# A change to a kernel

A Trainium2 kernel in Tile. Each change is traced through the code before it is run; then its result is given, and at the end why.

## The inputs

From the reference program:

~~~python
kernel_name = 'mk_gnn_preln_d2_gnn_r8_3f8e70'
~~~

The reference program's inputs, by name, type and shape:

~~~text
x: float32 [12500, 64]
src: int32 [212500]
dst: int32 [212500]
edge_attr_64: float32 [212500, 64]
L0_gnn_Wl: float32 [3, 64, 64]
L0_gnn_Wr: float32 [3, 64, 64]
L0_gnn_b: float32 [3, 64]
L1_gnn_W0: float32 [128, 64]
L1_gnn_b0: float32 [64]
L1_gnn_W1: float32 [64, 64]
L1_gnn_b1: float32 [64]
L1_gnn_W2: float32 [64, 64]
L1_gnn_b2: float32 [64]
~~~

## The kernel

This version passes the check below. Parts that the changes do not touch are left out, as marked.

~~~python
import heapq
from contextlib import ExitStack
from itertools import islice
import concourse.bass as bass
import concourse.tile as tile
from concourse import mybir
from concourse._compat import with_exitstack
from concourse.bass import ds
from concourse.masks import make_identity
F32 = mybir.dt.float32
I32 = mybir.dt.int32
BF16 = mybir.dt.bfloat16
# ... lines 13 to 26 left out
P = 128
D = 64
# ... lines 29 to 35 left out
WD = 5
FAR = 1 << 23
EK = 19
GB = 24
# ... lines 40 to 72 left out
):
    nc = tc.nc
    NB, T, EP = sz.nb, sz.t, sz.ep
    NL = Wl.shape[0]
    assert NB % 2 == 0
    HP = NB // 2
    CW = 2 * (-(-HP * WD // 2))
    NG = -(-NB // 4)
    assert EP - sz.e >= EK and CW <= 256 and GB % 4 == 0
    dense_groups = [(j, min(4, NB - j)) for j in range(GB, NB, 4)]
# ... lines 83 to 91 left out
    with tc.manual_schedule(engines={DVE, POOL}):
# ... lines 93 to 109 left out
        nc.vector.tensor_scalar(share, pid, float(EK), None, op0=ALU.mult)
        before = const.tile([P, NG], F32, name="before")
        halves = const.tile([P, WD + 1], F32, name="halves")
        mask4 = const.tile([P, 4], F32, name="mask4")
        start4 = const.tile([P, 4], F32, name="start4")
        sel = const.tile([P, WD, P], BF16, name="sel")
        with tc.tile_pool(name="setup", bufs=1) as s:
# ... lines 117 to 130 left out
            nc.vector.scalar_tensor_tensor(begin, q, float(WD), late, op0=ALU.mult, op1=ALU.subtract)
# ... lines 132 to 137 left out
            nc.vector.tensor_scalar(size, a, -1.0, float(WD), op0=ALU.mult, op1=ALU.add)
            first = s.tile([P, 1], F32, name="first")
            nc.vector.scalar_tensor_tensor(first, quarter, float(P), begin, op0=ALU.mult, op1=ALU.add)
            ng = iota(s, "ng", NG, 4 * P)
            nc.vector.tensor_scalar(node0, ng, first[:, :1], None, op0=ALU.add)
            nc.vector.tensor_scalar(before, node0, -1.0, 0.5, op0=ALU.mult, op1=ALU.add)
            ih = iota(s, "ih", WD + 1, 1)
# ... lines 145 to 149 left out
            for d in range(WD):
# ... lines 151 to 163 left out
    b1c = const.tile([D, 1], F32, name="b1c")
    b2r = const.tile([P, 1, D], F32, name="b2r")
    def load_weights():
        nc.sync.dma_start(wl2[:D], Wl.rearrange("l k d -> k l d"))
        nc.sync.dma_start(wl2[D:], Wl.rearrange("l k d -> k l d"))
        nc.sync.dma_start(wr1[:D], Wr.rearrange("l k d -> k l d"))
        nc.sync.dma_start(wr1[D : D + 1], bl.rearrange("(o l) d -> o l d", o=1))
        nc.sync.dma_start(w0, W0)
        nc.sync.dma_start(w1, W1)
        nc.sync.dma_start(w2, W2)
        nc.sync.dma_start(b0c, b0.rearrange("(d o) -> d o", o=1))
        nc.sync.dma_start(b1c, b1.rearrange("(d o) -> d o", o=1))
        nc.sync.dma_start(b2r[:, 0, :], b2.rearrange("(o d) -> o d", o=1).to_broadcast([P, D]))
    begins = const.tile([P, NG], F32, name="begins")
    cnt = const.tile([P, NG * 4], F32, name="cnt")
    inv = const.tile([P, NG * 4], F32, name="inv")
    inv_u = const.tile([P, NG * 4], F32, name="inv_u")
    twins = const.tile([P, NG, 4], F32, name="twins")
    nc.vector.memset(twins, 0.0)
    mine = const.tile([P, NG * 4], I32, name="mine")
    rows_of = const.tile([P, GB, EK], I32, name="rows_of")
    place = const.tile([P, GB, EK, 2], BF16, name="place")
    hts = [const.tile([D + 1, 4, P], F32, name=f"ht{i}") for i in range(2)]
    for t in hts:
        nc.gpsimd.memset(t[D : D + 1], 1.0)
    mat = [
        dram.tile([P, 2, HP, 2 * P], U16, name=f"mat{i}") for i in range(len(dense_groups))
    ]
    h_d = [dram.tile([P, NB, 3 * D], BF16, name=f"h_d{i}") for i in range(NL)]
    h_rows = [t.rearrange("p a c -> (p a) c") for t in h_d]
    def normed(pool, xb, n, bufs=None):
        m = pool.tile([P, n], F32, name="ln_m", bufs=bufs)
        nc.vector.tensor_reduce(m, xb, axis=AX.X, op=ALU.add)
        nc.vector.tensor_scalar(m, m, -1.0 / D, None, op0=ALU.mult)
        c = pool.tile([P, n, D], F32, name="ln_c", bufs=bufs)
        nc.vector.tensor_tensor(c, xb, m[:, :, None].to_broadcast([P, n, D]), op=ALU.add)
        sq = pool.tile([P, n, D], F32, name="ln_sq", bufs=bufs)
        nc.scalar.activation(sq, c, AF.Square)
        v = pool.tile([P, n], F32, name="ln_v", bufs=bufs)
        nc.vector.tensor_reduce(v, sq, axis=AX.X, op=ALU.add)
        nc.scalar.activation(v, v, AF.Sqrt, bias=eps_t, scale=1.0 / D)
        nc.vector.reciprocal(v, v)
        nc.vector.tensor_tensor(c, c, v[:, :, None].to_broadcast([P, n, D]), op=ALU.mult)
        return c
    def relu_steps(pool, o, to, bufs=2, last=nc.vector):
        n = o.shape[1]
        box = {}
        def rest():
            box["r"] = pool.tile([P, n, D], F32, name="rest", bufs=bufs)
            nc.vector.scalar_tensor_tensor(
                box["r"], o, 0.0, to[:, :, :D], op0=ALU.max, op1=ALU.subtract
            )
        return [
            lambda: nc.scalar.activation(to[:, :, :D], o, AF.Relu),
            rest,
            lambda: nc.scalar.copy(to[:, :, D : 2 * D], box["r"]),
            lambda: last.tensor_tensor(
                to[:, :, 2 * D :], box["r"], to[:, :, D : 2 * D], op=ALU.subtract
            ),
        ]
    class Carved:
        def __init__(self, t, bufs):
            self.t = t.rearrange("p a h n -> p (a h n)")
            self.bufs, self.at, self.places, self.uses = bufs, 0, {}, {}
        def tile(self, shape, dtype, name, bufs=None):
            size = 1
            for k in shape[1:]:
                size *= k
            if name not in self.places:
                self.places[name] = self.at
                self.at += self.bufs * size
            k = self.uses[name] = self.uses.get(name, -1) + 1
            o = self.places[name] + k % self.bufs * size
            t = self.t[: shape[0], o : o + size]
            return t if len(shape) == 2 else t.rearrange("p (a d) -> p a d", d=shape[2])
    HC = 7
    assert HP % HC == 0
    RING = HP // HC
    TURN = 2 * HC * (-(-RING // 2))
    class Weave:
# ... lines 244 to 249 stand in the diff
        def even(self, pos, fn):
            self.seq += 1
            heapq.heappush(self.evens, (pos * 1.5, self.seq, fn))
        def step(self, n):
            self.slots += n
            while self.evens and self.evens[0][0] <= self.slots:
                heapq.heappop(self.evens)[2]()
        def narrow(self, pos, sub, fn):
            self.seq += 1
            heapq.heappush(self.narrows, (sub, pos, self.seq, fn))
# ... lines 260 to 270 stand in the diff
                    due = [f for f in self.narrows if f[0] <= i and f[1] <= self.w]
                    for f in sorted(due):
# ... lines 273 to 278 stand in the diff
                while self.narrows:
                    heapq.heappop(self.narrows)[3]()
                if self.wides:
                    heapq.heappop(self.wides)[2]()
    def onehot(pool, codes, k0, k1, most=H1):
        n = k1 - k0
        t = pool.tile([P, most, P], BF16, name="own")
        nc.vector.tensor_tensor(
            t[:, :n].rearrange("p k (c t) -> p k c t", t=2),
            iota_l.rearrange("p (c t) -> p c t", t=2)[:, None].to_broadcast([P, n, D, 2]),
            codes[:, k0:k1, None, :].to_broadcast([P, n, D, 2]),
            op=ALU.is_equal,
        )
        return t
    HALVES = ((0, H1), (H1, EK))
    CUTS = [(k, min(k + QE, EK)) for k in range(0, EK, QE)]
    NC = len(CUTS)
    NGOT = 10
    psd = ctx.enter_context(tc.tile_pool(name="ps_dense", bufs=1, space=PSUM))
    psc = ctx.enter_context(tc.tile_pool(name="ps_conv", bufs=1, space=PSUM))
    psg = ctx.enter_context(tc.tile_pool(name="ps_got", bufs=1, space=PSUM))
    conv = ctx.enter_context(tc.tile_pool(name="conv", bufs=2))
    gots = ctx.enter_context(tc.tile_pool(name="got", bufs=NGOT))
    owns = ctx.enter_context(tc.tile_pool(name="own", bufs=2))
    class Layer:
        def __init__(self, l, rows, done, gap=0, kept=(conv, 2)):
            self.l, self.rows, self.done, self.gap, self.kept = l, rows, done, gap, kept
            self.psd, self.psc, self.psg = psd, psc, psg
            self.pool, self.got, self.own = conv, gots, owns
            self.weave = Weave()
            self.turns = 0
            self.fetched, self.owned = {}, {}
        def later(self, fns):
            for k, f in enumerate(fns):
                if self.gap:
                    self.weave.wide(self.weave.w + 2 + k * self.gap, f)
                else:
                    f()
        def hand_over(self, to):
            w = self.weave
            assert not w.evens
            for pos, _, f in sorted(w.wides, key=lambda a: a[:2]):
                to.weave.wide(pos - w.w, f)
            for sub, pos, _, f in sorted(w.narrows, key=lambda a: a[:3]):
                to.weave.narrow(pos - w.w, sub, f)
            self.weave, self.gap = to.weave, 0
        def group(self, at, j0, n):
            rows, c = self.rows, n * P
            box = {}
            def whole():
                p1 = self.psd.tile([P, 4 * P], F32, name="p1")[:, :c]
                for i in range(NB):
                    nc.tensor.matmul(
                        p1, rows[:, i, : 2 * D], at(i), start=i == 0, stop=i == NB - 1
                    )
                    yield
                box["e"] = self.pool.tile([P, 4 * P], F32, name="e1", bufs=1)[:, :c]
                nc.scalar.copy(box["e"], p1)
            def half():
                p2 = self.psd.tile([P, 4 * P], F32, name="p2")[:, :c]
                for i in range(NB):
                    h = slice(D * (i % 2), D * (i % 2) + D)
                    nc.tensor.matmul(
                        p2[h], rows[:, i, 2 * D :], at(i), start=i < 2, stop=i >= NB - 2
                    )
                    yield
                def add():
                    nc.vector.tensor_tensor(box["e"], box["e"], p2, op=ALU.add)
                self.later([add])
            w = self.weave
            w.narrow(w.w, 12, lambda: box.setdefault("ht", self.turn(j0, n)))
            w.run(whole(), half())
            w.wide(w.w + 5, lambda: self.mix(box["e"], box["ht"], j0, n, inv))
        def turn(self, j0, n):
            ht = hts[self.turns % 2]
            self.turns += 1
            pt = self.psc.tile([D, 4, P], F32, name="pt")
            for k in range(n):
                for i in range(3):
                    nc.tensor.matmul(
                        pt[:, k, :], self.rows[:, j0 + k, D * i : D * i + D], identb,
                        start=i == 0, stop=i == 2,
                    )
            nc.scalar.copy(ht[:D, :n, :], pt[:, :n, :])
            return ht
        def mix(self, agg, ht, j0, n, scale):
            l, rows = self.l, agg.shape[0]
            po = self.psc.tile([P, 2, 4, D], F32, name="po")
            for k in range(n):
                nc.tensor.matmul(
                    po[:, 0, k, :], agg[:, k * P : (k + 1) * P], wl2[:rows, l, :],
                    start=True, stop=True,
                )
                nc.tensor.matmul(
                    po[:, 1, k, :], ht[:, k, :], wr1[:, l, :], start=True, stop=True
                )
            pool, bufs = self.kept
            o = pool.tile([P, 4, D], F32, name="o", bufs=bufs)[:, :n, :]
            def scaled():
                nc.vector.tensor_tensor(
                    o, po[:, 0, :n, :], scale[:, j0 : j0 + n, None].to_broadcast([P, n, D]),
                    op=ALU.mult,
                )
                nc.vector.tensor_tensor(o, o, po[:, 1, :n, :], op=ALU.add)
            self.later([scaled] + self.done(o, j0, n))
        def fetch(self, i):
            if i >= EK * GB:
                return
            b, k = divmod(i, EK)
            t = self.got.tile([P, 3 * D], BF16, name="got")
            nc.gpsimd.indirect_dma_start(
                out=t, out_offset=None, in_=h_rows[self.l],
                in_offset=bass.IndirectOffsetOnAxis(ap=rows_of[:, b, k : k + 1], axis=0),
            )
            self.fetched[i] = t
        def mark(self, b, c):
            if c == NC:
                b, c = b + 1, 0
            if b < GB:
                t, k0 = onehot(self.own, place[:, b], *CUTS[c], QE), CUTS[c][0]
                for k in range(*CUTS[c]):
                    self.owned[b * EK + k] = t[:, k - k0, :]
        def fetch_first(self):
            for i in range(NGOT):
                self.fetch(i)
        def use(self, i):
            b, k = divmod(i, EK)
            if i == 0:
                self.mark(0, 0)
            if i % (2 * EK) == 0:
                self.pg = self.psg.tile([P, 2, 3 * D], F32, name="pg")
            if i % (4 * EK) == 0:
# ... lines 411 to 419 stand in the diff
                return
            nc.vector.tensor_reduce(
                self.ga[:, b % 4, :],
                self.pg[:, b % 2, :].rearrange("p (i d) -> p d i", i=3), axis=AX.X, op=ALU.add,
            )
            if b % 4 == 3:
                ga, j0, w = self.ga, b - 3, self.weave
                box = {}
                def sums():
                    pt = self.psc.tile([D, 4, P], F32, name="pt")
                    for k in range(4):
                        nc.tensor.transpose(pt[:, k, :], ga[:, k, :], ident)
                    box["agg"] = self.pool.tile([D, 4 * P], F32, name="gat", bufs=1)
                    nc.scalar.copy(box["agg"], pt.rearrange("p k n -> p (k n)"))
                def own_rows():
                    ht = self.turn(j0, 4)
                    w.wide(w.w + 9, lambda: self.mix(box["agg"], ht, j0, 4, inv_u))
                w.narrow(w.w + 1, 40, sums)
                w.narrow(w.w + 1, 68, own_rows)
    def first_of(at):
        return nc.values_load(
            at, engines=[SP], min_val=0, max_val=EP - EK * P,
            skip_runtime_bounds_check_because="it is clamped, and is not under 0",
        )
    def in_block(table, at0):
# ... lines 445 to 451 stand in the diff
    TW = 4 * P
    TT = EP // TW
    def rows_of_m(m):
        flat = m.rearrange("p a h n -> p (a h n)").bitcast(BF16)
        return flat[:, : NB * 3 * D].rearrange("p (a c) -> p a c", c=3 * D)
    rows_p = ctx.enter_context(tc.tile_pool(name="rows", bufs=1))
    m1_p = ctx.enter_context(tc.tile_pool(name="mats1", bufs=1))
    M = [P, 2, HP, 2 * P]
    with ExitStack() as s:
        rows0 = rows_p.tile([P, NB, 3 * D], BF16, name="rows")
        rows1 = []
        def done0(o, j0, n):
            if rows1:
                t = rows1[0][:, j0 : j0 + n, :]
            else:
                t = out0.tile([P, 4, 3 * D], BF16, name="out0")[:, :n, :]
            steps = relu_steps(layer.pool, o, t)
            return steps + [lambda: nc.sync.dma_start(h_d[1][:, j0 : j0 + n, :], t)]
        layer = Layer(0, rows0, done0, gap=6)
        heads = s.enter_context(tc.tile_pool(name="heads", bufs=1)).tile([P, TT], I16, name="heads")
        out0 = s.enter_context(tc.tile_pool(name="out0", bufs=2))
        idx = s.enter_context(tc.tile_pool(name="idx", bufs=1))
        ps_b = s.enter_context(tc.tile_pool(name="ps_build", bufs=3, space=PSUM))
        hot = s.enter_context(tc.tile_pool(name="hot", bufs=3))
        m0_p = s.enter_context(tc.tile_pool(name="mats0", bufs=1))
        tiles_d = dst[:EP, :].rearrange("(t e) o -> t (e o)", e=TW)
        def gather(to, table, at):
            nc.gpsimd.indirect_dma_start(
                out=to, out_offset=None, in_=table,
                in_offset=bass.IndirectOffsetOnAxis(ap=at, axis=0),
            )
        def index(j, box):
            n0 = node0[:, j : j + 1]
            at = begins[:, j : j + 1]
            own = 32 * min(4, NB - 4 * j)
            tile = lambda name, n, dtype=F32, bufs=2: idx.tile([P, n], dtype, name=name, bufs=bufs)
            def over(t, bias, n, dtype, name, to):
                nc.scalar.activation(
                    tile(name, TW, dtype, 1)[:, :n], t, AF.Sign, bias=bias, scale=1.0, accum_out=to
                )
            def tiles():
                box["s"] = tile("tile_s", 1)
                over(heads, before[:, j : j + 1], TT, I8, "signs", box["s"])
            def ends():
                box["tile"] = tile("tile_of", 1)
                nc.vector.tensor_scalar(
                    box["tile"], box["s"], -0.5, 1.0 - TT / 2, op0=ALU.mult, op1=ALU.max
                )
                tile_i = tile("tile_i", 1, I32)
                nc.vector.tensor_scalar(tile_i, box["tile"], TT / 2 - 1.0, None, op0=ALU.add)
                box["ends"] = tile("ends", TW, I32, 1)
                gather(box["ends"], tiles_d, tile_i[:, :1])
            def inside():
                box["in"] = tile("in_tile", 1)
                over(box["ends"], before[:, j : j + 1], TW, I8, "signs", box["in"])
            def edges():
                s = box["in"]
                nc.vector.tensor_scalar(
                    s, s, -0.5, TW / 2 + TW * (TT / 2 - 1.0), op0=ALU.mult, op1=ALU.add
                )
                nc.vector.scalar_tensor_tensor(
                    at, box["tile"], float(TW), s, op0=ALU.mult, op1=ALU.add
                )
                at_i = tile("at_i", 1, I32)
                nc.vector.tensor_scalar(at_i, at, float(EP - P), None, op0=ALU.min)
                box["to"], box["of"] = tile("to", P, I32), tile("of", P, I32)
                gather(box["to"], dst, at_i[:, :1])
                gather(box["of"], src, at_i[:, :1])
            def places():
                box["pos"], box["code"] = tile("pos", P), tile("code", P)
                pos, code = box["pos"], box["code"]
                nc.vector.tensor_scalar(pos, box["to"], n0, 7.0, op0=ALU.subtract, op1=ALU.min)
                nc.vector.scalar_tensor_tensor(
                    code, pos, float(1 << 14), box["of"], op0=ALU.mult, op1=ALU.add
                )
                behind = tile("junk", P, bufs=1)
                nc.vector.scalar_tensor_tensor(
                    behind, pos, size[:, :1], far, op0=ALU.is_ge, op1=ALU.mult
                )
                nc.vector.tensor_tensor(code, code, behind, op=ALU.max)
            def counts(d):
                if d == 0:
                    box["have"] = tile("have", WD + 1)
# ... lines 535 to 537 left out
            def alike():
# ... lines 539 to 545 left out
                have = tile("twice", WD)
                nc.vector.tensor_tensor(
                    have, box["have"][:, :WD], box["have"][:, 1:], op=ALU.subtract
                )
                box["by4"] = idx.tile([P, WD, 4], BF16, name="by4", bufs=2)
                nc.vector.tensor_tensor(
                    box["by4"], have[:, :, None].to_broadcast([P, WD, 4]),
                    mask4[:, None, :].to_broadcast([P, WD, 4]), op=ALU.mult,
                )
                box["first"] = tile("first", 4)
                nc.vector.tensor_scalar(box["first"], start4, at, None, op0=ALU.mult)
            return (
                [(0, tiles), (7, ends), (29, inside), (36, edges), (64, places)]
                + [(74 + 2 * d, lambda d=d: counts(d)) for d in range(WD + 1)]
                + [(91, alike)]
            )
        def by_block(j, box):
            four = slice(4 * j, 4 * j + 4)
            def sums():
                pi = box["pi"] = ps_b.tile([P, 2, 256], F32, name="pb")
                for d in range(WD):
                    nc.tensor.matmul(
                        pi[:, 0, :4], sel[:, d, :], box["by4"][:, d, :],
                        start=d == 0, stop=d == WD - 1,
                    )
                nc.tensor.matmul(pi[:, 0, 4:8], ones, box["first"], start=True, stop=True)
            def kept():
                pi = box["pi"]
                nc.vector.tensor_copy(cnt[:, four], pi[:, 0, :4])
                nc.vector.tensor_scalar(
                    mine[:, four], pi[:, 0, 4:8], share[:, :1], float(EP - EK),
# ... lines 577 to 582 left out
        def by_edge(j, box, then):
# ... lines 584 to 592 left out
            def cut():
# ... lines 594 to 603 left out
                nc.vector.tensor_scalar(weight, twice(b), 255.0, 1.0, op0=ALU.mult, op1=ALU.add)
                a = idx.tile([P, P], I32, name="a")
                b = idx.tile([P, P], I32, name="b")
                nc.vector.tensor_scalar(
                    a, ci, 8, 63, op0=ALU.logical_shift_right, op1=ALU.bitwise_and
                )
                nc.vector.tensor_scalar(b, ci, 14, None, op0=ALU.logical_shift_right)
                nc.vector.scalar_tensor_tensor(
                    col, twice(a), float(WD), twice(b), op0=ALU.mult, op1=ALU.add
                )
                then(tiles)
            return [(102, turned), (105, ints), (107, cut)]
        def lists(j):
            box = {}
            def edges(k0):
                if k0 == 0:
                    box["of"] = idx.tile([P, 4, EK], I32, name="l_of")
                    box["to"] = idx.tile([P, 4, EK], I32, name="l_to")
                    box["at"] = idx.tile([1, 4], I32, name="l_at", bufs=2)
                    nc.vector.tensor_scalar(
                        box["at"], mine[:1, 4 * j : 4 * j + 4], float(EP - EK * P), None,
                        op0=ALU.min,
                    )
                for k in (k0, k0 + 1):
                    at0 = first_of(box["at"][:, k : k + 1])
                    for to, ends in ((box["to"], dst), (box["of"], src)):
                        nc.sync.dma_start(to[:, k, :], in_block(ends, at0))
            def places():
                for k in range(4):
                    b = 4 * j + k
                    nc.vector.tensor_scalar(
                        place[:, b], box["to"][:, k, :, None].to_broadcast([P, EK, 2]),
                        float(b * P), None, op0=ALU.subtract,
                    )
                lo = idx.tile([P, 4, EK], I32, name="l_lo")
                nc.vector.tensor_scalar(lo, box["of"], P - 1, None, op0=ALU.bitwise_and)
                hi = idx.tile([P, 4, EK], I32, name="l_hi")
                nc.vector.tensor_scalar(hi, box["of"], 7, None, op0=ALU.logical_shift_right)
                nc.vector.scalar_tensor_tensor(
                    rows_of[:, 4 * j : 4 * j + 4, :], lo, float(NB), hi, op0=ALU.mult, op1=ALU.add
                )
            return [(108, lambda: edges(0)), (120, lambda: edges(2)), (150, places)]
        CUT = [(0, 10), (10, 18), (18, QW)]
        AHEAD = 2
        order = [len(dense_groups) - 1] + list(range(len(dense_groups) - 1))
        batches = [
            (t, k, q0, q1)
            for t, g in enumerate(order) for k in range(dense_groups[g][1]) for q0, q1 in CUT
        ]
        codes, ready = {}, {}
        made = {"wanted": 0, "done": 0}
        def hots(upto):
            made["wanted"] = max(made["wanted"], min(upto, len(batches)))
            while made["done"] < made["wanted"]:
                t, block, q0, q1 = batches[made["done"]]
                if t not in codes:
                    return
                lo, weight, col = codes[t]
                c = q1 - q0
                w = 32 * block + q0
                pairs = lambda t, k: t.rearrange("p (k t) -> p k t", t=2)[:, None].to_broadcast(
                    [P, c, k // 2, 2]
                )
                own = lambda t, k: t[:, w : w + c, None, :].to_broadcast([P, c, k // 2, 2])
                split = lambda t: t[:, :c].rearrange("p w (k t) -> p w k t", t=2)
                th = hot.tile([P, 10, P], BF16, name="h")
                tc_ = hot.tile([P, 10, CW], BF16, name="c")
                nc.vector.tensor_tensor(split(th), pairs(iota_l, P), own(lo, P), op=ALU.is_equal)
                nc.vector.tensor_tensor(split(th), split(th), own(weight, P), op=ALU.mult)
                nc.vector.tensor_tensor(
                    split(tc_), pairs(iota_c, CW), own(col, CW), op=ALU.is_equal
                )
                for k in range(c):
                    ready[t, block, q0 + k] = (th[:, k, :], tc_[:, k, : HP * WD])
                made["done"] += 1
        def build(m, t, n):
            def pair(block, q):
                for i, (t_, k, q0, _) in enumerate(batches):
                    if (t_, k, q0) == (t, block, q):
                        hots(i + 1 + AHEAD)
# ... lines 684 to 690 stand in the diff
                    m[:, block // 2, :, o : o + 2 * k].rearrange("p h (w d) -> p h w d", d=k),
                    pb[:, :, : HP * WD].rearrange("p w (h d) -> p h w d", d=WD)[:, :, :, :k],
                )
            return [
                lambda b=b, q=q: pair(b, q) for b in range(n) for q in range(0, QW, 2)
            ]
        def place_of(t):
            return m1_p if (len(order) - t) % 2 == 0 else m0_p
        def matrix(t):
            g = order[t]
            n = dense_groups[g][1]
            m = place_of(t).tile(M, U16, name="m")
            fills = build(m, t, n)
            for p in range(n // 2):
                last = fills[p * QW + QW - 1]
                def close(last=last, p=p):
                    last()
                    nc.sync.dma_start(mat[g][:, p], m[:, p])
                fills[p * QW + QW - 1] = close
            return m, fills
        def coded(t):
            j, box = dense_groups[order[t]][0] // 4, {}
            def then(tiles):
                codes[t] = tiles
                hots(0)
            return index(j, box) + by_edge(j, box, then)
        def listed(j):
            box = {}
            return index(j, box) + by_block(j, box) + lists(j)
        xv = x.rearrange("(a p) d -> p a d", p=P)
        LG = 7
        NLN = -(-NB // LG)
        scratch = place_of(1).tile(M, U16, name="m").bitcast(F32)
        ln = Carved(scratch, 5)
        norm = [{} for _ in range(NLN)]
        def blocks(k):
            return slice(k * LG, min(k * LG + LG, NB))
        def load_rows(k):
            if k < NLN:
                n = len(range(NB)[blocks(k)])
                norm[k]["x"] = ln.tile([P, n, D], F32, name="xb")
                nc.sync.dma_start(norm[k]["x"], xv[:, blocks(k), :])
        def norm_a(k):
            b = norm[k]
            n = b["x"].shape[1]
            m = ln.tile([P, n], F32, name="ln_m")
            nc.vector.tensor_reduce(m, b["x"], axis=AX.X, op=ALU.add)
            nc.vector.tensor_scalar(m, m, -1.0 / D, None, op0=ALU.mult)
            c = b["c"] = ln.tile([P, n, D], F32, name="ln_c")
            nc.gpsimd.tensor_tensor(c, b["x"], m[:, :, None].to_broadcast([P, n, D]), op=ALU.add)
            b["sq"] = ln.tile([P, n, D], F32, name="ln_sq")
            nc.scalar.activation(b["sq"], c, AF.Square)
        def norm_b(k):
            b = norm[k]
            v = b["v"] = ln.tile([P, b["c"].shape[1]], F32, name="ln_v")
            nc.vector.tensor_reduce(v, b["sq"], axis=AX.X, op=ALU.add)
            nc.scalar.activation(v, v, AF.Sqrt, bias=eps_t, scale=1.0 / D)
        def norm_c(k):
            c, v = norm[k]["c"], norm[k]["v"]
            n = c.shape[1]
            nc.vector.reciprocal(v, v)
            nc.gpsimd.tensor_tensor(c, c, v[:, :, None].to_broadcast([P, n, D]), op=ALU.mult)
            norm[k]["steps"] = relu_steps(ln, c, rows0[:, blocks(k), :], last=nc.gpsimd)
            norm[k]["steps"][0]()
        def norm_d(k):
            for f in norm[k]["steps"][1:]:
                f()
            nc.sync.dma_start(h_d[0][:, blocks(k), :], rows0[:, blocks(k), :])
        QT = TT // 2
        flat = scratch.rearrange("p a h n -> p (a h n)")
        end = flat.shape[1]
        head_f = flat[:1, end - TT :]
        head = flat[:1, end - 2 * TT : end - TT].bitcast(I32)
        def load_heads():
            firsts = dst[:EP, :].rearrange("(t e) o -> o t e", e=TW)[:, :, 0]
            with nc.allow_non_contiguous_dma(reason="one word of each tile"):
                for c in range(0, TT, QT):
                    nc.sync.dma_start(head[:, c : c + QT], firsts[:, c : c + QT])
        def spread_heads():
            for c in range(0, TT, QT):
                nc.vector.tensor_copy(head_f[:, c : c + QT], head[:, c : c + QT])
                ph = ps_b.tile([P, 2, 256], F32, name="pb").rearrange("p i n -> p (i n)")
                nc.tensor.matmul(
                    ph[:, :QT], ones[:1, :], head_f[:, c : c + QT], start=True, stop=True
                )
                nc.scalar.copy(heads[:, c : c + QT], ph[:, :QT])
        FIRST = 220
        with tc.manual_schedule(engines={PE, DVE, ACT, POOL}):
            w = layer.weave
            load_heads()
            for k in range(4):
                load_rows(k)
            load_weights()
            m, fills = matrix(0)
            c0, c1 = coded(0), coded(1)
            c0, c1 = ([f for _, f in c] for c in (c0, c1))
            other = {
                0: c0[2:3], 1: c0[3:4] + c1[0:1], 2: c1[1:2], 3: c0[4:5], 4: c0[5:11] + c1[2:3],
                5: c0[11:14] + c1[3:4], 6: c0[14:15] + [lambda: hots(1)], 7: [lambda: hots(2)],
                8: c1[4:5], 9: c1[5:11], 10: c1[11:12], 11: c1[12:14], 12: c1[14:15],
            }
            cuts = [0]
            for _, _, q0, q1 in batches[: dense_groups[order[0]][1] * len(CUT)]:
                cuts.append(cuts[-1] + (q1 - q0) // 2)
            spread_heads()
            for f in c0[:2]:
                f()
            for k in range(NLN + 3):
                if k < NLN:
                    norm_a(k)
                    load_rows(k + 4)
                for d, f in ((1, norm_b), (2, norm_c), (3, norm_d)):
                    if 0 <= k - d < NLN:
                        f(k - d)
                for f in other.get(k, []):
                    f()
                if 0 <= k - 8 < len(cuts) - 1:
                    for f in fills[cuts[k - 8] : cuts[k - 7]]:
                        f()
            def steps_at(at, fns):
# ... lines 811 to 817 stand in the diff
            for t, g in enumerate(order):
                if t + 1 < len(order):
                    m_next, fills = matrix(t + 1)
                    nw = 40 if len(fills) > 40 else len(fills)
                    wides = [(i + 0.5) / nw * NB for i in range(nw)]
                    narrows = [6 + i // 2 * 14 for i in range(len(fills) - nw)]
                    for f in fills:
                        if wides and (wides[0] < TURN or not narrows or narrows[0] >= TURN):
                            w.wide(w.w + wides.pop(0), f)
                        else:
                            w.narrow(w.w + 1, narrows.pop(0), f)
                else:
                    rows1.append(rows_of_m(m1_p.tile(M, U16, name="m")))
                    (a, n), (b, k) = (dense_groups[g] for g in order[t - 1 :])
                    assert (a + n, b + k) == (b, NB - dense_groups[order[0]][1])
                    for c0, c1 in ((0, GB - 4), (GB, a), (b + k, NB)):
                        for c in range(c0, c1, 12):
                            e = min(c + 12, c1)
                            nc.sync.dma_start(rows1[0][:, c:e, :], h_d[1][:, c:e, :])
                if t + 3 < len(order):
                    steps_at(w.w + NB - 15, coded(t + 3))
                view = m.bitcast(FP8)
                j0, n = dense_groups[g]
                layer.group(lambda i: view[:, : n // 2, i // 2, i % 2 :: 2], j0, n)
                if t + 1 < len(order):
                    m = m_next
        old = layer
    loads = ctx.enter_context(tc.tile_pool(name="loads", bufs=RING, reuse_waits="tile"))
    ed = ctx.enter_context(tc.tile_pool(name="edges", bufs=2))
    def columns(g):
        n = dense_groups[g][1]
        views = []
        for c in range(0, HP, HC):
            t = loads.tile([P, 2, HC, 2 * P], U16, name="t")
            for k in range(n // 2):
                nc.sync.dma_start(t[:, k], mat[g][:, k, c : c + HC, :])
            views.append(t.bitcast(FP8))
        return lambda i: views[i // 2 // HC][:, : n // 2, (i // 2) % HC, i % 2 :: 2]
    rows2 = rows_p.tile([P, NB, 3 * D], BF16, name="rows")
    LATE = 60
    need = [((g + 1) * NB, j0 + k) for g, (j0, n) in enumerate(dense_groups) for k in range(n)]
    need += [(spot(EK * (b | 3) + EK, LATE), b) for b in range(GB)]
    need.sort()
    blocks = [b for _, b in need] + [None, None]
    box = {}
    def load(b):
        if b is None:
            return
        raw = ed.tile([P, EK * D + 1], F32, name="raw")
        first = raw[:1, EK * D :].bitcast(I32)
        nc.vector.tensor_scalar(first, mine[:1, b : b + 1], float(EP - EK * P), None, op0=ALU.min)
        at0 = first_of(first)
        nc.sync.dma_start(raw[:, : EK * D], in_block(edge, at0))
        raw = raw[:, : EK * D].rearrange("p (k d) -> p k d", d=D)
        if b < GB:
            box[b] = raw, place[:, b]
            return
        to = ed.tile([P, EK], I32, name="e_to")
        nc.sync.dma_start(to, in_block(dst, at0))
        at = ed.tile([P, EK, 2], BF16, name="e_at")
        nc.vector.tensor_scalar(
            at, to[:, :, None].to_broadcast([P, EK, 2]), float(b * P), None, op0=ALU.subtract
        )
        box[b] = raw, at
    def cut(b, h):
        if b is None:
            return
        (raw, at), (k0, k1) = box[b], HALVES[h]
        n = k1 - k0
        c = ed.tile([P, H1, 3 * D], BF16, name="cut", bufs=3)[:, :n, :]
        rest = ed.tile([P, H1, D], F32, name="e_rest", bufs=1)[:, :n, :]
        nc.scalar.copy(c[:, :, :D], raw[:, k0:k1, :])
        nc.vector.tensor_tensor(rest, raw[:, k0:k1, :], c[:, :, :D], op=ALU.subtract)
        nc.scalar.copy(c[:, :, D : 2 * D], rest)
        nc.vector.tensor_tensor(c[:, :, 2 * D :], rest, c[:, :, D : 2 * D], op=ALU.subtract)
        box[b, h] = c, onehot(ed, at, k0, k1)
    with ExitStack() as s:
        def done1(o, j0, n):
            t = rows2[:, j0 : j0 + n, :]
            steps = relu_steps(layer.pool, o, t)
            return steps + [lambda: nc.scalar.dma_start(h_d[2][:, j0 : j0 + n, :], t)]
        layer = Layer(1, rows1[0], done1)
        work = s.enter_context(tc.tile_pool(name="judge", bufs=1))
        psum = s.enter_context(tc.tile_pool(name="ps_judge", bufs=1, space=PSUM))
# ... lines 902 to 907 left out
                after = work.tile([P, n], I32, name="after")
# ... lines 909 to 920 left out
        def verdict(bad):
# ... lines 922 to 930 left out
            nc.vector.tensor_scalar(said[:, 1:2], said[:, 1:2], float(EK * P), None, op0=ALU.is_gt)
# ... lines 932 to 935 left out
        with tc.manual_schedule(engines={PE, POOL}):
            w = layer.weave
            old.hand_over(layer)
            w.wide(40, layer.fetch_first)
# ... lines 940 to 942 left out
            spread(layer, 90)
            w.wide(steps - 90, lambda: load(blocks[0]))
            w.wide(steps - 75, lambda: load(blocks[1]))
            w.wide(steps - 50, lambda: cut(blocks[0], 0))
            w.wide(steps - 30, lambda: cut(blocks[0], 1))
            for g, (j0, n) in enumerate(dense_groups):
                layer.group(columns(g), j0, n)
        old = layer
    with ExitStack() as s:
        mlp = Carved(m1_p.tile(M, U16, name="m").bitcast(F32), 4)
        layer = Layer(2, rows2, lambda o, j0, n: [lambda: second(o, j0, n)], kept=(mlp, 4))
# ... lines 954 to 956 left out
        w = layer.weave
        yv = out.rearrange("(a p) d -> p a d", p=P)
        cats = {}
        def add(b, h, last):
# ... lines 961 to 963 left out
            for k in range(k0, k1):
                nc.tensor.matmul(
                    box["pe"], o[:, k - k0, :], c[:, k - k0, :], start=k == 0, stop=k == EK - 1
                )
            if k1 == EK:
# ... lines 969 to 1011 left out
        with tc.manual_schedule(engines={PE}):
            old.hand_over(layer)
            w.wide(25, layer.fetch_first)
            spread(layer, LATE)
            gap = (steps - 40) // NB
            spots, at = [], steps
            for i in reversed(range(NB)):
                at = min(need[i][0] - 12, at - gap, int((i + 0.3) / NB * (steps - 40)))
                spots.append(at)
            spots.reverse()
            for i, (_, b) in enumerate(need):
                def first(b=b, i=i):
# ... lines 1024 to 1029 left out
                w.wide(spots[i], first)
                w.wide(spots[i] + gap / 2, then)
            for g, (j0, n) in enumerate(dense_groups):
                layer.group(columns(g), j0, n)
# ... lines 1034 to 1053 left out
):
    nc = tc.nc
    NB, NP, T, EP = sz.nb, sz.np, sz.t, sz.ep
# ... lines 1057 to 1059 left out
    keep = ctx.enter_context(tc.tile_pool(name="keep", bufs=1))
# ... lines 1061 to 1070 left out
    before = const.tile([P, P], F32, name="before")
# ... lines 1072 to 1094 left out
    for layer in range(NL):
        nc.scalar.dma_start(brow[:, layer, :], bl[layer : layer + 1, :].to_broadcast([P, D]))
# ... lines 1097 to 1115 left out
    first = keep.tile([P, NB], I32, name="first")
# ... lines 1117 to 1171 left out
    def sort_edges():
        with ExitStack() as s:
            big = s.enter_context(tc.tile_pool(name="sort_big", bufs=1))
            work = s.enter_context(tc.tile_pool(name="sort", bufs=2))
            psum = s.enter_context(tc.tile_pool(name="sort_ps", bufs=2, space=PSUM))
# ... lines 1177 to 1215 left out
                    to = work.tile([P, 1], I32, name="to")
# ... lines 1217 to 1230 left out
            pb = psum.tile([P, 1], F32, name="pb")
            nc.tensor.matmul(pb, below, run[:, sz.kb - 1 : sz.kb], start=True, stop=True)
            start = big.tile([P, 1], F32, name="start")
            nc.vector.tensor_copy(start, pb)
# ... lines 1235 to 1262 left out
    with ExitStack() as s:
        work = s.enter_context(tc.tile_pool(name="index", bufs=1))
        two = s.enter_context(tc.tile_pool(name="index2", bufs=3))
        psum = s.enter_context(tc.tile_pool(name="index_ps", bufs=2, space=PSUM))
# ... lines 1267 to 1339 left out
        nc.vector.tensor_add(first, begin[:, :NB], skip)
    def edge_sums(table, to, W, name, edges=None):
# ... lines 1342 to 1394 left out
    with ExitStack() as s:
        big = s.enter_context(tc.tile_pool(name="perm", bufs=1))
        psum = s.enter_context(tc.tile_pool(name="perm_ps", bufs=2, space=PSUM))
# ... lines 1398 to 1408 left out
    def conv(layer, table, W):
        last = layer == NL - 1
        with ExitStack() as s:
            work = s.enter_context(tc.tile_pool(name=f"conv{layer}", bufs=3))
            got_p = s.enter_context(tc.tile_pool(name=f"got{layer}", bufs=8))
            psum = s.enter_context(tc.tile_pool(name=f"conv{layer}_ps", bufs=3, space=PSUM))
            done = 0
            for j0, j1 in sz.groups:
                n = j1 - j0
                pt = psum.tile([P, 4, P], F32, name="pt")
                for j in range(j0, j1):
                    got = got_p.tile([P, W], F32, name="got")
                    nc.gpsimd.indirect_dma_start(
                        out=got, out_offset=None, in_=table,
                        in_offset=bass.IndirectOffsetOnAxis(ap=first[:, j : j + 1], axis=0),
# ... lines 1424 to 1435 left out
                for k in range(n):
                    nc.tensor.matmul(
                        po[:, k, :], ct[:, k, :], wcat[:, layer, :], start=True, stop=True
                    )
                o = work.tile([P, 4, D], F32, name="o")
                nc.vector.tensor_tensor(
                    o[:, :n, :], po[:, :n, :],
                    brow[:, layer : layer + 1, :].to_broadcast([P, n, D]), op=ALU.add,
# ... lines 1444 to 1446 left out
                else:
                    nc.scalar.activation(cat[:, j0:j1, D:], o[:, :n, :], AF.Relu)
                    if j1 - done >= 16 or j1 == NB:
                        store_state(h_d[layer + 1], done, j1)
                        done = j1
    conv(0, wide_d, 2 * D)
    for layer in range(1, NL):
        edge_sums(h_d[layer], sums_d[layer - 1], D, f"sum{layer}")
        conv(layer, sums_d[layer - 1], D)
    with ExitStack() as s:
        work = s.enter_context(tc.tile_pool(name="mlp", bufs=3))
        psum = s.enter_context(tc.tile_pool(name="mlp_ps", bufs=2, space=PSUM))
# ... lines 1459 to 1531 left out
~~~

## The check

Each version is built for the chip and then run in the instruction-level simulator with its race detector on. The run must end, and the outputs must be finite and agree with the reference within bounds. A version can fail by a data race, a semaphore race, a deadlock, NaN or inf, wrong values, a read of memory that it has not written, or a refusal by the build. The simulator fills memory that was never written with NaN and refuses most reads of bytes that still belong to an earlier tile. Tile gives a tile its slot at its first write; tiles of one tag take their slots in the order in which the code first writes them, while other ready work may be reordered; a deadlock over slots is found when the kernel is built.

## Change 1, to the kernel above

~~~diff
--- before.py
+++ after.py
@@ -244,6 +244,7 @@
         def __init__(self):
             self.w, self.seq, self.wides, self.narrows = 0, 0, [], []
             self.slots, self.evens = 0, []
+            self.halved = False
         def wide(self, pos, fn):
             self.seq += 1
             heapq.heappush(self.wides, (pos, self.seq, fn))
@@ -260,11 +261,13 @@
         def run(self, whole, half):
             half = enumerate(half)
             for n in (TURN, None):
+                self.halved = False
                 for _ in islice(whole, n):
                     self.w += 1
                     self.step(1)
                     while self.wides and self.wides[0][0] <= self.w:
                         heapq.heappop(self.wides)[2]()
+                self.halved = True
                 for i, _ in islice(half, n):
                     if i % 2:
                         self.step(1)
@@ -273,6 +276,10 @@
                         self.narrows.remove(f)
                         f[3]()
                     heapq.heapify(self.narrows)
+            self.halved = False
+        def product(self, out, lhsT, rhs, start, stop):
+            for h in (slice(0, D), slice(D, P)) if self.halved else (slice(0, P),):
+                nc.tensor.matmul(out[h], lhsT[:, h], rhs, start=start, stop=stop)
         def rest(self):
             assert not self.evens
             while self.wides or self.narrows:
@@ -411,9 +418,9 @@
                 self.ga = self.pool.tile([P, 4, D], F32, name="ga", bufs=2)
             if k % QE == 0:
                 self.mark(b, k // QE + 1)
-            nc.tensor.matmul(
+            self.weave.product(
                 self.pg[:, b % 2, :], self.owned.pop(i), self.fetched.pop(i),
-                start=k == 0, stop=k == EK - 1,
+                k == 0, k == EK - 1,
             )
             self.fetch(i + NGOT)
             if k + 1 < EK:
@@ -445,7 +452,8 @@
         return table[ds(at0, EK * P), :].rearrange("(p k) d -> p (k d)", k=EK)
     steps = NB * len(dense_groups)
     def spot(i, first):
-        return first + i * (steps - first - 90) / (EK * GB)
+        b, k = divmod(i, EK)
+        return first + (b * (EK + 2) + k + 2) * (steps - first - 90) / ((EK + 2) * GB)
     def spread(layer, first):
         for i in range(EK * GB):
             layer.weave.even(spot(i, first), lambda i=i: layer.use(i))
@@ -684,7 +692,7 @@
                 pb = ps_b.tile([P, 2, 256], F32, name="pb")
                 for i in range(2):
                     h, c = ready.pop((t, block, q + i))
-                    nc.tensor.matmul(pb[:, i, : HP * WD], h, c, start=True, stop=True)
+                    layer.weave.product(pb[:, i, : HP * WD], h, c, True, True)
                 k = WD if q < Q5 else WD - 1
                 o = P * (block % 2) + WD * q - max(q - Q5, 0)
                 nc.scalar.copy(
@@ -811,7 +819,7 @@
                 for a, f in fns:
                     w.wide(at + a, f)
             for j in range(GB // 4):
-                steps_at(spot(4 * EK * j, FIRST) - (255 if j else 205), listed(j))
+                steps_at(spot(4 * EK * j, FIRST) - (255 if j else 215), listed(j))
             w.wide(FIRST - 50, layer.fetch_first)
             spread(layer, FIRST)
             steps_at(1 - 15, coded(2))
~~~

### Trace

1. The diff, hunk by hunk.
 - `Weave.__init__` gains the Python flag `halved`.
 - `run` sets it False before each whole slice, True before each half slice, and False at the end. `product` emits either one matmul or two, on partitions 0-63 and 64-127 of `out`, with the matching columns of `lhsT`.
 - `use` sends the `pg` accumulation (one bank, 2 x 192 fp32) through `product`.
 - `spot` goes from 19 to 21 units per block, with an offset of 2. This moves uses, lists and `need`.
 - `pair` in `build` sends the `pb` products (2 x 256 fp32, one full bank, 3 slots) through `product`.
 - The first `listed` offset goes from 205 to 215.

2. Names and shapes in `product`. `out` is `self.pg[:, b % 2, :]`, [128,192], so `out[h]` is [64,192]. `lhsT` is `t[:, k - k0, :]`, [128,128], so `lhsT[:, h]` is [128,64]. `rhs` is the `got` tile [128,192]. For `pair`, `h` is `th[:, k, :]` and `c` has `HP * WD` columns, at most 256. The comprehension-free loop variable `h` is local to `product`. The `pop` calls sit in the argument list, so each runs once and both halves see the same operand. All shapes agree.

3. Legality of the second half: K is 128, M is 64, and the output starts at partition 64. The Trainium skill says the column tile is where the output starts, at 0/32/64/96. The unchanged `p2[h]` with `h = slice(D * (i % 2), ...)` uses the same geometry. Can two row tiles meet in a bank? Every product here contracts over all 128 rows, so only column tiles differ, and these hold disjoint partitions.

4. Written bits in `pg`. A block of 19 products may begin whole and go on halved, or the reverse. Start whole at k=0: bits over all four quadrants are cleared, then the 192 columns are set. A later halved k=7 with start False adds on quadrants 0-1, then on 2-3. Start halved at k=0: the first half clears and sets quadrants 0-1, the second 2-3; a whole k=1 adds everywhere. The Trainium skill gives the clear as bank by written quadrants, so the second half's start cannot clear the first's bits. Block b+1 starts at k=0 only after block b's k=18, since `spot` is monotone; it clears bits, not the data of the other 192 columns. The sum is the same for each output element.

5. `pb`: each i is a single start-and-stop product. i=1 clears bits only, and i=0 needs no further add. After both halves all 128 partitions of both column ranges are written before `nc.scalar.copy` reads.

6. Whose `weave` is it in `pair`? `layer.weave` is looked up at call time. In setup the flag is False from `__init__`. Inside `run`, wides fire with False; evens and narrows in the half loop fire with True. After `hand_over`, `self.weave = to.weave` is also a `Weave`. A stale flag would change only the split, never the result.

7. `spot` in numbers. HP is a multiple of 7 and CW is at most 256; take NB = 98 (the size itself is in left-out lines). Then there are 19 dense groups, `steps` = 1862, TURN = 56. In layer 0 the unit is (1862-220-90)/504 = 3.079. Use 0 lies at 226.2, use 18 at 281.6, use 19 at 290.8, the last use (b=23, k=18) at 220 + 503 x 3.079 = 1768.9. The evens run out before 1862, so `assert not w.evens` holds.

8. Does list 0 finish before its fetches? It starts at 226.2 - 215 = 11.2, and `places` comes at 161.2. `fetch_first` is at 170, later, and `mark(0, 0)` runs at the first use. Lists for j>0 end 105 before their first use; the fetches lead by ten uses, about 37. Rows and `place` are written first.

9. Slot `ends` (bufs=1) is written at start+7 and read at start+29. Coded indices occupy [98m-8, 98m+14], the first one [-7, 15]. List 0 now holds [18.2, 40.2], clear of 15 and of 90. List 1 holds [236.8, 258.8], clear of 210 and 286. List 2 writes at 495.5 while coded m=5 is read only at 504: an overlap. List 3 is read at 776.2, one position after coded m=8 wants the slot at 776. List 5 writes at 1271.5 while coded m=13 is read at 1288.

10. Can such an overlap deadlock? The gather blocks the POOL queue, and the fetches behind it wait. PE would stall only after the ten fetched rows are used up, and ACT would reach `inside` only if PE kept going. Worst case, list 5: from w=1272 to 1288 there are 16 whole slots plus 21 slots of the half loop crossing 1274, 37 slots or 24.7 positions, at 3.079 about 8 uses, 9 with rounding. Ten rows are already issued, so ACT reaches `inside` and frees the slot. The old spacing gave 22 + 21 = 43 slots, 28.7 positions at 3.404, also 8 to 9 uses. List 2 crosses no half loop, 8 slots, 2 uses. The margin is small but present.

11. `pb` is also taken by `by_block`, from `sums` to `kept`, whose positions are left out; they fall between 91 and 108. The coded steps printed as 102, 105, 107 suggest a short span. Shifted lists put 102..107 at 113-118, 332-337, 590-595, 849-854, 1108-1113 and 1366.5-1371.5, none crossing a half loop at 98m or 98m+56. So no burst of narrow fills comes between them.

12. Layer 1 has first use at 90 + 2 x 3.34 against `fetch_first` at 40. In layer 2, `need` for b<24 moves about 6.8 later: 352, 637.5, 922.8, 1208, 1493.5, 1778.8. Dense deadlines stand at 98 multiples (294/392, 588/686, 882/980 and so on), so the sorted order is unchanged. Is a cat still made before its `second`? For b=3 the last use falls in the half loop with w=350, `own_rows` waits until w=392, and `mix` comes at 401. The new spot is at most 340, with `then` at 349. The j=2 case has `then` at most near 920 and `mix` near 989. Both precede the reader.

13. Release of operands: where a product is halved, its `got` and `own` tiles have two PE readers in place of one, both issued at the same place in the order. The slot's next write waits for the last reader; no reader was moved behind a blocked writer.

14. Weighing. The split is arithmetically neutral, and bank bits follow quadrants. The riskiest new access is the mixed whole and halved accumulation in `pg`, closed by `start=start` being passed to both halves with disjoint quadrants. The next risk is the `ends` overlap at list 5, closed by NGOT = 10 fetched rows against about 9 uses. No failure follows from the printed lines; the forecast is a pass, with residual doubt on slot timing at the hidden size.

Verdict before the run: it passes the check (chance of passing: 82 in 100).

### Result

The version passed the check. It also gave the right result on a Trainium2 chip.

## Why change 1 passed

A near version read memory that it had not written, or went out of bounds:

~~~text
RuntimeError: Attempt to read data for sbuf tensor rows_of_177 (id: 60) accessed memory that's uninitialized
~~~

From that version to this one:

~~~diff
--- before.py
+++ after.py
@@ -820,5 +820,5 @@
                     w.wide(at + a, f)
             for j in range(GB // 4):
-                steps_at(spot(4 * EK * j, FIRST) - (255 if j else 205), listed(j))
+                steps_at(spot(4 * EK * j, FIRST) - (255 if j else 215), listed(j))
             w.wide(FIRST - 50, layer.fetch_first)
             spread(layer, FIRST)
~~~

The deciding place is the first list of blocks against the first fetches. The new `spot` puts use 0 two units after `FIRST`. Taking NB = 98 and 19 dense groups, as the printed asserts allow, a unit is 1552/504 = 3.08, so `spot(0, FIRST)` moves from 220 to 226.2.

`places`, at offset 150, is the only printed writer of `rows_of`, and `w.wide(FIRST - 50, layer.fetch_first)` stays at 170. With `(255 if j else 215)` the list starts at 11.2 and `places` is due at 161.2, so it is emitted before the ten fetches read `rows_of[:, b, k : k + 1]`. With 205 it is due at 171.2, after `fetch_first`, and the first indirect DMA is emitted with no earlier write to depend on. That is the message's uninitialized read of `rows_of_177`. The old `spot` gave 165, so 205 was enough there.

The deciding rule comes from the code and the message: a read must follow its write in the order in which the weave calls the functions. The split matmuls are sound because both halves get the same `start` on different quadrants. The Trainium skill's PSUM page limits the clear to the bank's written quadrants.

The trace in hindsight. The forecast was right. Step 8 decided it: `places` at 161.2 against `fetch_first` at 170. It did not try the unchanged 205, which would give 171.2, and step 14 ranked the mixed `pg` accumulation and the `ends` overlap above this margin of about nine positions. The result settles the doubts of steps 4 and 10: the mixed accumulation is right, and the overlap at list 5, about 8 uses against ten fetched rows, does not deadlock. Step 7's NB = 98 is a guess, though one that fits the asserts. Step 11 rests on left-out positions of `sums` and `kept`, and step 12 on the left-out bodies of `first` and `then`.

To carry over. When a change shifts a shared position formula in a weave of deferred calls, recompute every writer placed relative to it against every reader placed at a fixed position, above all the first table fill against the first fetch.
